# A change to a kernel

A Trainium2 kernel in raw Bass for eight cores. Each change is traced through the code before it is run; then its result is given, and at the end why.

## The reference

~~~python
import numpy as np
import jax
import jax.numpy as jnp
def _softmax(x, axis=-1):
    return jax.nn.softmax(x, axis=axis)
def _gelu(x):
    return jax.nn.gelu(x, approximate=True)
def _silu(x):
    return jax.nn.silu(x)
def _sigmoid(x):
    return jax.nn.sigmoid(x)
def _layernorm(x, axis=-1, eps=1e-5):
    m = jnp.mean(x, axis=axis, keepdims=True)
    v = jnp.var(x, axis=axis, keepdims=True)
    return (x - m) / jnp.sqrt(v + eps)
def _scatter_add(tgt, idx, src, axis=0):
    return tgt.at[idx].add(src)
def _segment_sum(src, seg, n):
    return jax.ops.segment_sum(src, seg, n)
kernel_name = 'mk_recurrent_d1_jaxref_1024_3e0338'
def setup_inputs(seed: int = 0):
    np.random.seed(seed)
    _w = jnp.asarray
    def _L0_attn_setup():
        import jax, jax.numpy as jnp
        import numpy as np
        B, S, D = (8, 2048, 1024)
        key = jax.random.key(seed)
        k1, k2, k3, k4 = jax.random.split(key, 4)
        return {'hidden_states': jax.random.normal(k1, (B, S, D), dtype=jnp.float32), 'w_dec_attn': jax.random.normal(k2, (D, D), dtype=jnp.float32), 'w_out': jax.random.normal(k3, (D, 2 * D), dtype=jnp.float32) * 0.02, 'b_out': jnp.zeros((D,), dtype=jnp.float32)}
    _L0_attn_in = _L0_attn_setup()
    def _L0_ffn_setup():
        import jax, jax.numpy as jnp
        import numpy as np
        HIDDEN = 1024
        INTER = 4096
        N_EXPERTS = 8
        TOP_K = 2
        INIT_STD = 0.02
        key = jax.random.key(seed)
        ks = jax.random.split(key, 6)
        x = jax.random.normal(ks[0], (2, 1024, HIDDEN), dtype=jnp.float32)
        Wg = jax.random.normal(ks[1], (N_EXPERTS, HIDDEN), dtype=jnp.float32) * INIT_STD
        W1 = jax.random.normal(ks[2], (N_EXPERTS, HIDDEN, INTER), dtype=jnp.float32) * INIT_STD
        b1 = jnp.zeros((N_EXPERTS, INTER), dtype=jnp.float32)
        W2 = jax.random.normal(ks[3], (N_EXPERTS, INTER, HIDDEN), dtype=jnp.float32) * INIT_STD
        b2 = jnp.zeros((N_EXPERTS, HIDDEN), dtype=jnp.float32)
        return {'x': x, 'Wg': Wg, 'W1': W1, 'b1': b1, 'W2': W2, 'b2': b2}
    _L0_ffn_in = _L0_ffn_setup()
    _d = {
        "L0_attn_hidden_states": _L0_attn_in["hidden_states"],
        "L0_attn_w_dec_attn": _L0_attn_in["w_dec_attn"],
        "L0_attn_w_out": _L0_attn_in["w_out"],
        "L0_attn_b_out": _L0_attn_in["b_out"],
        "L0_ffn_Wg": _L0_ffn_in["Wg"],
        "L0_ffn_W1": _L0_ffn_in["W1"],
        "L0_ffn_b1": _L0_ffn_in["b1"],
        "L0_ffn_W2": _L0_ffn_in["W2"],
        "L0_ffn_b2": _L0_ffn_in["b2"],
    }
    _x0 = _d["L0_attn_hidden_states"]
    _d["L0_attn_hidden_states"] = jax.random.normal(jax.random.fold_in(jax.random.key(seed), 1), (2, 8192, 1024), dtype=_x0.dtype)
    del _x0
    return _d
def reference(L0_attn_hidden_states, L0_attn_w_dec_attn, L0_attn_w_out, L0_attn_b_out, L0_ffn_Wg, L0_ffn_W1, L0_ffn_b1, L0_ffn_W2, L0_ffn_b2):
    def _L0_attn_ref(hidden_states, w_dec_attn, w_out, b_out):
        import jax, jax.numpy as jnp
        import numpy as np
        B, S, D = (8, 2048, 1024)
        b, s, d = hidden_states.shape
        q = hidden_states @ w_dec_attn
        scores = jnp.einsum('bid,bjd->bij', q, hidden_states)
        i_idx = jnp.arange(s)[:, None]
        j_idx = jnp.arange(s)[None, :]
        mask = j_idx < i_idx
        mask = mask.at[0, 0].set(True)
        attn = jax.nn.softmax(jnp.where(mask, scores, -jnp.inf), axis=-1)
        context = jnp.einsum('bij,bjd->bid', attn, hidden_states)
        combined = jnp.concatenate([hidden_states, context], axis=-1)
        out = jnp.tanh(combined @ w_out.T + b_out)
        return out
    def _L0_ffn_ref(x, Wg, W1, b1, W2, b2):
        import jax, jax.numpy as jnp
        import numpy as np
        HIDDEN = 1024
        INTER = 4096
        N_EXPERTS = 8
        TOP_K = 2
        INIT_STD = 0.02
        orig_shape = x.shape
        xt = x.reshape(-1, HIDDEN)
        T = xt.shape[0]
        logits = xt @ Wg.T
        topk_logits, topk_idx = jax.lax.top_k(logits, TOP_K)
        w = jax.nn.softmax(topk_logits, axis=-1)
        rows = jnp.arange(T)[:, None]
        gates = jnp.zeros((T, N_EXPERTS), xt.dtype).at[rows, topk_idx].add(w)
        h = jnp.einsum('th,ehi->tei', xt, W1) + b1
        h = jax.nn.gelu(h, approximate=False)
        o = jnp.einsum('tei,eih->teh', h, W2) + b2
        y = jnp.einsum('te,teh->th', gates, o)
        return y.reshape(orig_shape)
    x = L0_attn_hidden_states
    xn = _layernorm(x, axis=-1)
    s = _L0_attn_ref(xn, L0_attn_w_dec_attn, L0_attn_w_out, L0_attn_b_out)
    g = _silu(_L0_ffn_ref(xn, L0_ffn_Wg, L0_ffn_W1, L0_ffn_b1, L0_ffn_W2, L0_ffn_b2))
    x = x + s * g
    return x
~~~

## The kernel

This version passes the check below. Parts that the changes do not touch are left out, as marked.

~~~python
from contextlib import ExitStack
import numpy as np
import ml_dtypes
import concourse.bass as bass
import concourse.mybir as mybir
from concourse.bass_utils import run_bass_kernel_spmd
F32 = mybir.dt.float32
BF16 = mybir.dt.bfloat16
I32 = mybir.dt.int32
U8 = mybir.dt.uint8
AF = mybir.ActivationFunctionType
ALU = mybir.AluOpType
AX = mybir.AxisListType
D = 1024
NE = 8
S = 8192
TQ = 2048
# ... lines 18 to 30 stand in the diff
def n_chunks(u):
    c2, qt = UNITS[u]
    return 1 if qt == 2 * c2 else 2
def is_last(u):
    c2, qt = UNITS[u]
    return qt // 2 == c2
def key_tiles(u):
    c2, qt = UNITS[u]
# ... lines 39 to 41 left out
    return [16 + (c2 + 1) * 8 + i for i in range(8) if i * (nun - 2) // 8 == u - PAIR_U0[c2]]
def build_nc():
    nc = bass.Bass("TRN2", target_bir_lowering=False)
    def din(name, shape, dt=F32):
        return nc.dram_tensor(name, shape, dt, kind="ExternalInput").ap()
    def scratch(name, shape, dt=BF16):
        return nc.dram_tensor(name, shape, dt, kind="Internal").ap()
    d_xq, d_xk = din("xq", [TQ, D]), din("xk", [S, D])
# ... lines 50 to 56 stand in the diff
    d_cf = din("cnst_f", [128, 320])
    d_y = nc.dram_tensor("y", [TQ, D], F32, kind="ExternalOutput").ap()
    d_xs, d_os = scratch("x_sorted", [NSLOT, D]), scratch("o_sorted", [NSLOT, D])
    d_xT, d_ctx = scratch("xT_own", [128, NQT * D]), scratch("ctx_own", [TQ, D])
    d_gT = scratch("gates_T", [NE, TQ])
    with ExitStack() as stack:
        e = stack.enter_context
        def sem(name):
            return e(nc.semaphore(name))
        rA = e(nc.sbuf_tensor("rA", [128, 32 * KB], U8))
        rB = e(nc.sbuf_tensor("rB", [128, 32 * KB], U8))
        rC = e(nc.sbuf_tensor("rC", [128, 64 * KB], U8))
        rD = e(nc.sbuf_tensor("rD", [128, 64 * KB], U8))
        idb = e(nc.sbuf_tensor("idb", [128, 128], BF16))
        cb = e(nc.sbuf_tensor("cb", [128, 256], BF16))
        cf = e(nc.sbuf_tensor("cf", [128, 64], F32))
        masks = e(nc.sbuf_tensor("masks_sb", [128, 1024], BF16))
        wgT = e(nc.sbuf_tensor("wgT", [128, 64], BF16))
        stats = e(nc.sbuf_tensor("stats", [128, 64], F32))
# ... lines 76 to 79 left out
        pbuf = e(nc.sbuf_tensor("pbuf", [128, 2 * 1024], BF16))
        ptb = e(nc.sbuf_tensor("ptb", [128, 1024], BF16))
        cnb = e(nc.sbuf_tensor("cnb", [128, 1024], BF16))
        slot1 = e(nc.sbuf_tensor("slot1", [128, 16], I32))
# ... lines 84 to 92 stand in the diff
        q_fm = part(rB, 0, 32 * KB, BF16)
        wout = part(rB, 0, 32 * KB, BF16)
        ctx = part(rC, 0, 64 * KB, F32)
# ... lines 96 to 147 stand in the diff
        t_cT, t_out, t_yb = sem("t_cT"), sem("t_out"), sem("t_yb")
        v_step, v_zero, v_var, v_xT = sem("v_step"), sem("v_zero"), sem("v_var"), sem("v_xT")
        v_mask, v_gd, v_gate, v_cnt, v_gT, v_slot, v_widx = (
            sem(n) for n in ("v_mask", "v_gd", "v_gate", "v_cnt", "v_gT", "v_slot", "v_widx"))
        v_nm, v_cx, v_cn = sem("v_nm"), sem("v_cx"), sem("v_cn")
        v_o, v_cT, v_y, v_out = sem("v_o"), sem("v_cT"), sem("v_y"), sem("v_out")
        a_step, a_xn, a_q, a_ge = sem("a_step"), sem("a_xn"), sem("a_q"), sem("a_ge")
        a_e, a_p, a_h, a_ta, a_si = sem("a_e"), sem("a_p"), sem("a_h"), sem("a_ta"), sem("a_si")
        block = e(nc.Block())
# ... lines 157 to 166 stand in the diff
            for i in range(1, 4):
                load_x(i)
            sp.dma_start(out=cb[:, :], in_=d_cb).then_inc(l_c, 16)
            for i in range(2):
                sp.dma_start(out=masks[:, i * 512:(i + 1) * 512], in_=d_mask[i]).then_inc(l_c, 16)
            sp.dma_start(out=cf_r, in_=d_cf[:, 64:320]).then_inc(l_c, 16)
            for i in range(4, 16):
                load_x(i)
            sp.wait_ge(v_zero, 1)
# ... lines 176 to 185 stand in the diff
            sp.dma_start(out=d_xT, in_=xT).then_inc(o_sp, 16)
            sp.wait_ge(v_gT, 1)
            sp.dma_start(out=d_gT, in_=gT_st[0:8, :]).then_inc(o_gT, 16)
            sp.wait_ge(t_q, 32)
            sp.wait_ge(t_lg, 16)
            sp.wait_ge(o_sp, 16)
            for u in range(NU):
                if u == 0:
                    for i in key_tiles(0) + key_tiles(1):
                        load_x(i)
                if u + 2 < NU:
                    for i in key_tiles(u + 2):
                        load_x(i)
                if is_last(u):
                    qt = UNITS[u][1]
                    sp.wait_ge(v_cn, qt + 1)
                    sp.dma_start(out=d_ctx[qt * 128:(qt + 1) * 128, :], in_=cnb[:, :]).then_inc(o_ctx, 16)
            def load_xg(b):
                if b >= 2:
                    sp.wait_ge(t_h, 32 * (b - 1))
# ... lines 206 to 245 stand in the diff
            g.wait_ge(v_slot, 2)
            g.wait_ge(o_fill, 6 * 16)
            for tt in range(NQT):
                for sl in (slot1, slot2):
                    g.indirect_dma_start(
                        out=d_xs, out_offset=bass.IndirectOffsetOnAxis(ap=sl[:, tt:tt + 1], axis=0),
                        in_=xn_tm[:, tt * 1024:(tt + 1) * 1024], in_offset=None,
                        bounds_check=last_slot).then_inc(o_sc, 16)
            g.wait_ge(v_widx, 2)
            g.wait_ge(t_q, 32)
            g.wait_ge(t_lg, 16)
            g.wait_ge(o_sp, 16)
            for b in range(NB):
                if b >= 2:
                    g.wait_ge(a_h, 32 * (b - 1))
                g.indirect_dma_start(
                    out=b1s[:, (b % 2) * 32:(b % 2 + 1) * 32], out_offset=None, in_=d_b1,
# ... lines 263 to 305 stand in the diff
                else:
                    src = ktm[(i - 16) // 4 % 4][:, (i % 4) * 1024:(i % 4 + 1) * 1024]
                bank = TK[i % 2] if i < 24 else psK
                if i >= 24:
                    t.wait_ge(v_xT, i)
                for fc in range(8):
                    x = t.transpose(bank[:, fc * 128:(fc + 1) * 128], src[:, fc * 128:(fc + 1) * 128], idb[:, :])
                x.then_inc(t_xT, 1)
            t.wait_ge(l_c, 6 * 16)
            for i in range(4):
                turn(i)
            t.wait_ge(l_wdec, 8 * 16)
            for n in range(32):
                ts, fcp = divmod(n, 8)
                if fcp == 0:
                    t.wait_ge(v_xT, 4 * ts + 4)
# ... lines 322 to 331 left out
                elif n < 16:
                    if n == 12:
                        t.wait_ge(l_wg, 16)
                    for qt in range(4 * (n - 12), 4 * (n - 12) + 4):
                        t.wait_ge(v_xT, qt + 1)
# ... lines 337 to 341 left out
                elif n == 18:
# ... lines 343 to 345 left out
                    t.matmul(psX[:, 512:640], ones, mask, start=True, stop=True).then_inc(t_rt, 1)
# ... lines 347 to 355 left out
            def scores(u, c):
# ... lines 357 to 359 left out
                if c == 0:
                    t.wait_ge(v_xT, 16 + 8 * (c2 + 1))
# ... lines 362 to 378 left out
            def pv(u):
# ... lines 380 to 392 left out
                x.then_inc(t_pv, 1)
# ... lines 394 to 396 left out
            for u in range(NU):
                new = key_tiles(u - 1) if u else []
                if u + 1 < NU:
                    scores(u + 1, 0)
                turn_p(u)
                for i in new[0:1]:
                    turn(i)
                if u + 1 < NU:
                    scores(u + 1, 1)
                for i in new[1:2]:
                    turn(i)
                pv(u)
                for i in new[2:]:
                    turn(i)
# ... lines 411 to 419 stand in the diff
                    elif m == 0:
# ... lines 421 to 427 stand in the diff
                    t.wait_ge(v_o, b * NTT)
# ... lines 429 to 443 stand in the diff
                            x.then_inc(t_o, 1)
                    if ich % 2 == 1:
# ... lines 446 to 458 stand in the diff
            t.wait_ge(l_wo, 16 * 16)
            t.wait_ge(l_fc, 2 * 16)
            t.wait_ge(l_gT, 16)
            t.wait_ge(v_o, NB * NTT)
            for qt in range(NQT):
                sl = qt % 2
                if qt >= 2:
                    t.wait_ge(a_ta, qt - 1)
                if qt + 1 < NQT:
                    turn_c(qt + 1)
                if qt:
                    t.wait_ge(v_y, 2 * qt - 1)
                for dh in range(2):
                    x = t.matmul(psX[:, dh * 512:(dh + 1) * 512], f_gT[0:8, qt * 128:(qt + 1) * 128],
                                 f_b2[0:8, dh * 512:(dh + 1) * 512], start=True, stop=True)
                x.then_inc(t_yb, 1)
# ... lines 475 to 481 stand in the diff
                                     lhs[:, fc * 128:(fc + 1) * 128],
                                     wout[:, (src * 8 + fc) * 1024 + dh * 512:(src * 8 + fc) * 1024 + (dh + 1) * 512],
                                     start=(src == 0 and fc == 0), stop=False)
                for dh in range(2):
                    x = t.matmul(psS[:, sl * 1024 + dh * 512: sl * 1024 + (dh + 1) * 512], ones[0:1, :],
                                 f_bo[0:1, dh * 512:(dh + 1) * 512], start=False, stop=True)
                x.then_inc(t_out, 1)
        @block.vector
        def _(v):
            steps = [0]
            def step(inst):
                inst.then_inc(v_step, 1)
                steps[0] += 1
# ... lines 495 to 505 stand in the diff
                v.wait_ge(t_xT, i + 1)
                if i < 24:
                    bank = TK[i % 2]
                else:
                    bank = psK
                if i < 16:
                    v.tensor_copy(xT[:, i * 1024:(i + 1) * 1024], bank[:, :]).then_inc(v_xT, 1)
                else:
                    dst = kfm[(i - 16) // 4 % 4].rearrange("p (c n) -> p c n", c=8)
                    v.tensor_copy(dst[:, :, (i % 4) * 128:(i % 4 + 1) * 128],
                                  bank[:, :].rearrange("p (c n) -> p c n", c=8)).then_inc(v_xT, 1)
            v.memset(zero[:, :], 0.0).then_inc(v_zero, 1)
            step(v.memset(alpha[:, :], 0.0))
            v.wait_ge(l_c, 6 * 16)
            for i in range(NQT):
                stat(i)
                if i >= 2:
                    evac(i - 2)
            evac(NQT - 2)
            evac(NQT - 1)
            def arr(k):
                return rt[:, k * 128:(k + 1) * 128]
            def te(a):
                return a.rearrange("p (t e) -> p t e", e=8)
            def by_t(a):
                return a.unsqueeze(2).to_broadcast([128, 16, 8])
            L, eq, oh1, L2, oh2, pos, cnt, incl, base = (arr(k) for k in range(9))
            col = rt[:, 1280:1536]
            m1, r1, m2, r2, d12, ex = (col[:, k * 16:(k + 1) * 16] for k in range(6))
# ... lines 535 to 541 stand in the diff
            v.wait_ge(t_lg, 16)
            step(v.tensor_copy(L, psX[:, 0:128]))
            def choose(src, m, r, oh):
                step(v.reduce_max(m, te(src), axis=AX.X))
                step(v.tensor_tensor(te(eq), te(src), by_t(m), ALU.is_ge))
                step(v.tensor_tensor(eq, eq, tie, ALU.mult))
                step(v.reduce_max(r, te(eq), axis=AX.X))
                step(v.tensor_tensor(te(oh), te(eq), by_t(r), ALU.is_equal))
            choose(L, m1, r1, oh1)
            step(v.scalar_tensor_tensor(L2, oh1, -1.0e30, L, ALU.mult, ALU.add))
            choose(L2, m2, r2, oh2)
            v.tensor_tensor(mask_b, oh1, oh2, ALU.add).then_inc(v_mask, 1)
# ... lines 554 to 557 left out
            step(v.tensor_tensor(g2, ex, g1, ALU.mult))
            step(v.tensor_tensor(te(eq), te(oh1), by_t(g1), ALU.mult))
            step(v.tensor_tensor(te(L2), te(oh2), by_t(g2), ALU.mult))
            v.tensor_tensor(gate_b, eq, L2, ALU.add).then_inc(v_gate, 1)
# ... lines 562 to 568 left out
            step(v.tensor_tensor(w3, n_e.to_broadcast([128, 8, NTHR]),
                                 thr.unsqueeze(1).to_broadcast([128, 8, NTHR]), ALU.is_gt))
            step(v.reduce_sum(nblk, w3, axis=AX.X))
            step(v.tensor_tensor_scan(bend, tie[:, 7:8].to_broadcast([128, 8]), nblk, 0.0, ALU.mult, ALU.add))
            step(v.tensor_tensor(bsta, bend, nblk, ALU.subtract))
            step(v.scalar_tensor_tensor(base.rearrange(et, t=16), bsta.unsqueeze(2).to_broadcast([128, 8, 16]),
                                        float(BT), base.rearrange(et, t=16), ALU.mult, ALU.add))
            v.tensor_tensor(te(pos), base.rearrange("p (e t) -> p t e", t=16), te(psX[:, 0:128]),
                            ALU.add).then_inc(v_cnt, 1)
            v.wait_ge(v_cnt, 1)
            for oh, s_f, s_i in ((oh1, s1f, slot1), (oh2, s2f, slot2)):
                step(v.tensor_tensor(eq, oh, pos, ALU.mult))
                step(v.reduce_sum(s_f, te(eq), axis=AX.X))
                v.tensor_copy(s_i[:, :], s_f).then_inc(v_slot, 1)
            w4 = wide[:, 0:8 * NB].rearrange("p (b e) -> p b e", e=8)
            step(v.tensor_tensor(w4, bend.unsqueeze(1).to_broadcast([128, NB, 8]),
# ... lines 585 to 596 stand in the diff
                stat(i)
                if i >= 18:
                    evac(i - 2)
            evac(22)
            evac(23)
            def softmax(u):
                c2, qt = UNITS[u]
                k = qt * 8 + c2
                sc = psS[:, (u % 2) * 1024:(u % 2) * 1024 + 512 * n_chunks(u)]
                v.wait_ge(t_s, u + 1)
                if is_last(u):
                    dg = sc[:, 512 * (n_chunks(u) - 1):512 * n_chunks(u)]
                    step(v.tensor_tensor(dg, dg, masks[:, 0:512] if qt == 0 else masks[:, 512:1024], ALU.add))
# ... lines 610 to 613 left out
                else:
                    v.scalar_tensor_tensor(nm[:, k:k + 1], mx, -1.0, nm[:, k - 1:k], ALU.mult, ALU.min).then_inc(v_nm, 1)
            def rescale(u):
# ... lines 617 to 619 left out
                v.wait_ge(t_pv, u + 1)
                if c2 == 0:
                    if qt == 4:
                        v.wait_ge(t_q, 32)
                    elif qt == 8:
                        v.wait_ge(o_sc, 32 * 16)
                    v.tensor_copy(c_t, psX[:, :]).then_inc(v_cx, 1)
                else:
                    v.scalar_tensor_tensor(c_t, c_t, alpha[:, k:k + 1], psX[:, :], ALU.mult, ALU.add).then_inc(v_cx, 1)
                if is_last(u):
                    step(v.tensor_tensor_scan(lsum[:, 0:c2 + 1], alpha[:, qt * 8:k + 1], rsum[:, qt * 8:k + 1], 0.0,
                                              ALU.mult, ALU.add))
                    step(v.reciprocal(lsum[:, 8:9], lsum[:, c2:c2 + 1]))
                    v.wait_ge(v_cx, u + 1)
                    if qt:
                        v.wait_ge(o_ctx, 16 * qt)
                    else:
                        v.wait_ge(o_fill, 6 * 16)
                    v.tensor_scalar_mul(cnb[:, :], c_t, lsum[:, 8:9]).then_inc(v_cn, 1)
            v.wait_ge(l_c, 6 * 16)
            softmax(0)
            for u in range(NU):
                new = key_tiles(u - 1) if u else []
                for i in new[0:1]:
                    evac(i)
                if u + 1 < NU:
# ... lines 646 to 653 left out
            for b in range(NB):
                for k in range(NTT):
                    n = b * NTT + k
                    if k < NTT - 1:
# ... lines 658 to 666 stand in the diff
                if qt >= 2:
                    v.wait_ge(t_out, qt - 1)
                else:
                    v.wait_ge(t_w, NB * 16)
# ... lines 671 to 692 stand in the diff
            def step(inst):
                inst.then_inc(a_step, 1)
                steps[0] += 1
                s.wait_ge(a_step, steps[0])
            def norm(i):
                so = (i % 4) * 16
                var, neg, nb = stats[:, so + 13:so + 14], stats[:, so + 12:so + 13], stats[:, so + 14:so + 15]
                s.wait_ge(v_var, i + 1)
                step(s.activation(var, var, AF.Ln, bias=eps))
                step(s.activation(var, var, AF.Exp, scale=-0.5))
                step(s.activation(nb, neg, AF.Identity, scale=var))
                if i < 16:
                    dst = xn_tm[:, i * 1024:(i + 1) * 1024]
                else:
                    dst = ktm[(i - 16) // 4 % 4][:, (i % 4) * 1024:(i % 4 + 1) * 1024]
                    if i == 28:
# ... lines 709 to 715 stand in the diff
            for n in range(32):
                ts, fcp = divmod(n, 8)
                if n < 10:
                    norm(6 + n)
                s.wait_ge(t_q, n + 1)
                s.copy(q_fm[:, fcp * 2048 + ts * 512: fcp * 2048 + (ts + 1) * 512],
                       psS[:, (n % 4) * 512:(n % 4 + 1) * 512]).then_inc(a_q, 1)
                if n == 17:
                    s.wait_ge(v_gd, 1)
                    s.activation(rt[:, 1360:1376], rt[:, 1344:1360], AF.Exp).then_inc(a_ge, 1)
                if 22 <= n < 30:
                    norm(16 + n - 22)
            def softmax(u):
# ... lines 729 to 736 left out
                s.activation(pbuf[:, (u % 2) * 1024:(u % 2) * 1024 + w], psS[:, (u % 2) * 1024:(u % 2) * 1024 + w],
                             AF.Exp, bias=nm[:, k:k + 1], accum_out=rsum[:, k:k + 1]).then_inc(a_e, 1)
            def copy_p(u):
                w = 512 * n_chunks(u)
                s.wait_ge(t_p, u + 1)
                if u:
                    s.wait_ge(t_pv, u)
# ... lines 744 to 751 left out
            for b in range(NB):
                s.wait_ge(l_b1[b % 2], 16 * (b // 2 + 1))
                if b:
                    s.wait_ge(t_w, b * 16)
                else:
                    s.wait_ge(v_cn, NQT)
                for ich in range(32):
                    s.wait_ge(t_h, b * 32 + ich + 1)
                    s.activation(h_sb[:, ich * BT:(ich + 1) * BT], HB[ich % 2][:, 0:BT], AF.Gelu,
                                 bias=b1s[:, (b % 2) * 32 + ich:(b % 2) * 32 + ich + 1]).then_inc(a_h, 1)
            s.wait_ge(t_w, NB * 16)
            for qt in range(NQT):
                sl = qt % 2
                s.wait_ge(t_out, qt + 1)
                if qt >= 2:
                    s.wait_ge(v_out, qt - 1)
                s.activation(f_th[sl], psS[:, sl * 1024:(sl + 1) * 1024], AF.Tanh).then_inc(a_ta, 1)
                s.wait_ge(v_y, 2 * qt + 2)
                s.activation(f_sg[sl], f_y[sl], AF.Silu).then_inc(a_si, 1)
    return nc
# ... lines 772 to 783 stand in the diff
    cf[:, 64:192] = (np.arange(128) % 16 != 0)
    cf[:, 192:320] = 8 - np.arange(128) % 8
    shared = {
        "w_dec": arr("L0_attn_w_dec_attn").reshape(8, 128, D),
# ... lines 788 to 797 stand in the diff
        "cnst_bf": np.concatenate([
            np.triu(np.ones((128, 128), dtype=np.float32), k=1),
            np.ones((128, 128), dtype=np.float32)], axis=1).astype(ml_dtypes.bfloat16),
        "cnst_f": cf,
    }
    in_maps = []
    i, j = np.arange(128)[:, None], np.arange(512)[None, :]
    for core in range(8):
        s, m = core // 4, core % 4
        allow = np.broadcast_to(j < m * 128 + i, (2, 128, 512)).copy()
# ... lines 808 to 810 left out
        im["xk"] = np.ascontiguousarray(x[s])
        im["xq"] = np.ascontiguousarray(x[s].reshape(16, 4, 128, D)[:, m]).reshape(TQ, D)
        im["masks"] = np.where(allow, np.float32(0.0), np.float32(NEG)).astype(ml_dtypes.bfloat16)
# ... lines 814 to 827 left out
~~~

## The check

Each version is built for the chip and then run in the instruction-level simulator with its race detector on. The run must end, and the outputs must be finite and agree with the reference within bounds. A version can fail by a data race, a semaphore race, a deadlock, NaN or inf, wrong values, a read of memory that it has not written, or a refusal by the build. The simulator fills memory that was never written with NaN and refuses most reads of bytes that still belong to an earlier tile. The race detector takes semaphore waits and drains, with what follows from them, as order. Queue order serves between TensorE's matmuls and transposes, except in the row-tile case below; on another engine it does not order a compute instruction's write after an earlier compute instruction's read, whatever the distance. It also counts as data races, when nothing orders them, two engines on one PSUM bank and 32-partition quadrant, reads included; two matmuls from different row tiles of one tiling mode into one bank and quadrant; and two Pool instructions in which different Q7 cores both read or both write the same 16 partitions, the cores being counted from each operand's start partition. A wait on an engine's compute instruction covers its earlier compute instructions. Most reads of SBUF or PSUM bytes last written under another tensor's name are refused, padding included.

## Change 1, to the kernel above

~~~diff
--- before.py
+++ after.py
@@ -18,13 +18,13 @@
 NQT = 16
 NEG = -3.0e38
 KB = 1024
-BT = 384
+BT = 256
 NTT = BT // 128
 NB = (2 * TQ - NE) // BT + NE
 NSLOT = NB * BT
 NTHR = -(-TQ // BT)
-RING = 24
 NPC = 32
+NWROW = NE * 16 * 128
 UNITS = [(c2, qt) for c2 in range(8) for qt in range(2 * c2, NQT)]
 NU = len(UNITS)
 PAIR_U0 = [min(u for u in range(NU) if UNITS[u][0] == c) for c in range(8)] + [NU]
@@ -50,7 +50,7 @@
     d_mask = din("masks", [2, 128, 512], BF16)
     d_wdec, d_wout = din("w_dec", [8, 128, D]), din("w_out", [16, 128, D])
     d_bout, d_wg = din("b_out", [1, D]), din("WgT", [128, 64])
-    d_w1, d_w2 = din("W1r", [NE * 16 * 128, 2048]), din("W2r", [NE * 16 * 128, 2048])
+    d_w1, d_w2 = din("W1r", [NWROW + 128, 2048]), din("W2r", [NWROW + 128, 2048])
     d_b1, d_b2 = din("b1r", [NE * 128, 32]), din("b2", [NE, D])
     d_idb = din("ident_bf", [128, 128], BF16)
     d_cb = din("cnst_bf", [128, 256], BF16)
@@ -84,9 +84,9 @@
         slot2 = e(nc.sbuf_tensor("slot2", [128, 16], I32))
         widx = e(nc.sbuf_tensor("widx", [128, NB * 16], I32))
         b1idx = e(nc.sbuf_tensor("b1idx", [128, NB], I32))
+        zero = cnb
         gw = e(nc.sbuf_tensor("gw", [128, 32], F32))
         b1s = e(nc.sbuf_tensor("b1s", [128, 64], F32))
-        zero = cnb
         def part(r, lo, size, dt):
             return r[:, lo:lo + size].bitcast(dt)
         xT = part(rA, 0, 32 * KB, BF16)
@@ -96,52 +96,55 @@
         wdec = part(rC, 16 * KB, 16 * KB, BF16)
         xn_tm = part(rC, 32 * KB, 32 * KB, BF16)
         h_sb = part(rC, 0, 64 * BT, BF16)
-        xg = [part(rC, 24 * KB + i * 16 * BT, 16 * BT, BF16) for i in range(2)]
-        ost = [part(rC, 36 * KB + i * 2 * KB, 2 * KB, BF16) for i in range(6)]
-        f_x = [part(rC, 48 * KB + i * 4 * KB, 4 * KB, F32) for i in range(2)]
-        f_xT = [part(rC, 56 * KB + i * 2 * KB, 2 * KB, BF16) for i in range(2)]
-        f_ctx = [part(rC, 60 * KB + i * 2 * KB, 2 * KB, BF16) for i in range(2)]
+        xg = [part(rA, 12 * KB, 4 * KB, BF16), part(rC, 16 * KB, 4 * KB, BF16)]
+        ost = [part(rC, 20 * KB + i * 2 * KB, 2 * KB, BF16) for i in range(4)]
         kfm = [part(rD, i * 16 * KB, 8 * KB, BF16) for i in range(4)]
         ktm = [part(rD, i * 16 * KB + 8 * KB, 8 * KB, BF16) for i in range(4)]
         rt = part(rD, 32 * KB, 8 * KB, F32)
         gT_st = part(rD, 56 * KB, 4 * KB, BF16)
-        xst0 = [part(rD, 40 * KB + i * 4 * KB, 4 * KB, F32) for i in range(4)]
-        xst1 = [part(rA, 16 * KB + i * 4 * KB, 4 * KB, F32) for i in range(4)]
-        ring = [part(rA, i * 4 * KB, 4 * KB, BF16) for i in range(8)]
+        xst = [part(rD, 40 * KB + i * 4 * KB, 4 * KB, F32) for i in range(4)]
+        xst += [part(rA, i * 4 * KB, 4 * KB, F32) for i in range(3)]
+        ring = [part(rA, (16 + i * 4) * KB, 4 * KB, BF16) for i in range(4)]
+        ring += [part(rC, (28 + i * 4) * KB, 4 * KB, BF16) for i in range(5)]
         ring += [part(rD, i * 4 * KB, 4 * KB, BF16) for i in range(16)]
-        f_o1 = [part(rA, i * 2 * KB, 2 * KB, BF16) for i in range(2)]
-        f_o2 = [part(rA, 4 * KB + i * 2 * KB, 2 * KB, BF16) for i in range(2)]
-        f_cT = [part(rA, 8 * KB + i * 2 * KB, 2 * KB, BF16) for i in range(2)]
-        f_th = [part(rA, 12 * KB + i * 2 * KB, 2 * KB, BF16) for i in range(2)]
-        f_sg = [part(rA, 16 * KB + i * 2 * KB, 2 * KB, BF16) for i in range(2)]
-        f_y = [part(rA, 20 * KB + i * 4 * KB, 4 * KB, F32) for i in range(2)]
-        f_gT = part(rD, 0, 4 * KB, BF16)
-        f_b2 = part(rD, 4 * KB, 2 * KB, BF16)
-        f_bo = part(rD, 6 * KB, 2 * KB, BF16)
+        ring += [part(rC, (48 + i * 4) * KB, 4 * KB, BF16) for i in range(4)]
+        ring += [part(rA, i * 4 * KB, 4 * KB, BF16) for i in range(3)]
+        f_x = [part(rD, i * 4 * KB, 4 * KB, F32) for i in range(4)]
+        f_xT = [part(rD, (16 + i * 2) * KB, 2 * KB, BF16) for i in range(4)]
+        f_ctx = [part(rA, (16 + i * 2) * KB, 2 * KB, BF16) for i in range(4)]
+        f_cT = [part(rA, (24 + i * 2) * KB, 2 * KB, BF16) for i in range(2)]
+        f_gT = part(rA, 28 * KB, 4 * KB, BF16)
+        f_y = [part(rC, (28 + i * 4) * KB, 4 * KB, F32) for i in range(2)]
+        f_th = [part(rC, (36 + i * 2) * KB, 2 * KB, BF16) for i in range(2)]
+        f_sg = [part(rC, (40 + i * 2) * KB, 2 * KB, BF16) for i in range(2)]
+        f_b2, f_bo = part(rC, 44 * KB, 2 * KB, BF16), part(rC, 46 * KB, 2 * KB, BF16)
+        f_o1 = [part(rD, (28 + i * 2) * KB, 2 * KB, BF16) for i in range(4)]
+        f_o2 = [part(rD, (36 + i * 2) * KB, 2 * KB, BF16) for i in range(4)]
         tri, ones = cb[:, 0:128], cb[:, 128:256]
         eps, mp1 = cf[:, 0:1], cf[:, 2:4]
         pidx, pcol = cf[:, 8:24], cf[:, 1:2]
         thr, bnum = cf[:, 24:24 + NTHR], cf[:, 40:40 + NB]
         cf_r = part(rD, 60 * KB, KB, F32)
         rst, tie = cf_r[:, 0:128], cf_r[:, 128:256]
-        def xst(i):
-            return (xst0 if i < 24 else xst1)[i % 4]
+        def xs_at(i):
+            return (i % 4, i // 4 + 1) if i < 24 else (4 + (i - 24) % 3, (i - 24) // 3 + 1)
         psS = e(nc.psum_tensor("psS", [128, 2048], F32))
         psX = e(nc.psum_tensor("psX", [128, 1024], F32))
         psT = e(nc.psum_tensor("psT", [128, 1024], BF16))
         psK = e(nc.psum_tensor("psK", [128, 1024], BF16))
         TK = [psT, psK]
         HB = [psT[:, :].bitcast(F32), psK[:, :].bitcast(F32)]
-        psO = [psS[:, 0:1024], psS[:, 1024:2048], psX[:, :]]
+        psO = [psS[:, 0:1024], psS[:, 1024:2048]]
         l_c, l_wg, l_wdec = sem("l_c"), sem("l_wg"), sem("l_wdec")
-        l_x = [sem(f"l_x{i}") for i in range(4)]
-        l_w = [sem(f"l_w{i}") for i in range(RING)]
+        l_x = [sem(f"l_x{i}") for i in range(7)]
+        l_w = [sem(f"l_w{i}") for i in range(NPC)]
         l_xg, l_b1 = [sem("l_xg0"), sem("l_xg1")], [sem("l_b10"), sem("l_b11")]
         l_wo, l_fc, l_gT = sem("l_wo"), sem("l_fc"), sem("l_gT")
-        l_f, l_o = [sem("l_f0"), sem("l_f1")], [sem("l_o0"), sem("l_o1")]
+        l_f = [sem(f"l_f{i}") for i in range(4)]
+        l_fx, l_o = [sem(f"l_fx{i}") for i in range(4)], [sem(f"l_o{i}") for i in range(4)]
         o_fill, o_sc, o_sp, o_gT, o_ctx = (sem(n) for n in ("o_fill", "o_sc", "o_sp", "o_gT", "o_ctx"))
-        o_os = [sem(f"o_os{i}") for i in range(6)]
-        o_y = [sem("o_y0"), sem("o_y1")]
+        o_os = [sem(f"o_os{i}") for i in range(4)]
+        o_y = [sem(f"o_y{i}") for i in range(4)]
         t_xT, t_q, t_lg, t_rt, t_gT = (sem(n) for n in ("t_xT", "t_q", "t_lg", "t_rt", "t_gT"))
         t_s, t_p, t_pv = sem("t_s"), sem("t_p"), sem("t_pv")
         t_h, t_w, t_o = sem("t_h"), sem("t_w"), sem("t_o")
@@ -157,10 +160,11 @@
         @block.sync
         def _(sp):
             def load_x(i):
-                if i >= 4:
-                    sp.wait_ge(a_xn, i - 3)
+                sl, turn = xs_at(i)
+                if turn > 1:
+                    sp.wait_ge(a_xn, i - 3 if i < 24 else i - 2)
                 src = d_xq[i * 128:(i + 1) * 128, :] if i < 16 else d_xk[(i - 16) * 128:(i - 15) * 128, :]
-                sp.dma_start(out=xst(i), in_=src).then_inc(l_x[i % 4], 16)
+                sp.dma_start(out=xst[sl], in_=src).then_inc(l_x[sl], 16)
             load_x(0)
             sp.dma_start(out=cf[:, :], in_=d_cf[:, 0:64]).then_inc(l_c, 16)
             sp.dma_start(out=idb[:, :], in_=d_idb).then_inc(l_c, 16)
@@ -176,10 +180,11 @@
             nr = NSLOT // 128
             xs3 = d_xs.rearrange("(p r) d -> p r d", p=128)
             for i in range(6):
-                load_x(16 + i)
                 lo, hi = nr * i // 6, nr * (i + 1) // 6
                 sp.dma_start(out=xs3[:, lo:hi, :],
                              in_=zero[:, :].unsqueeze(1).to_broadcast([128, hi - lo, 1024])).then_inc(o_fill, 16)
+            for i in range(16, 22):
+                load_x(i)
             load_x(22)
             load_x(23)
             sp.wait_ge(v_xT, 16)
@@ -206,40 +211,46 @@
                 sp.dma_start_transpose(out=xg[b % 2].rearrange("p (c n) -> p c n", c=8),
                                        in_=d_xs[b * BT:(b + 1) * BT, :]).then_inc(l_xg[b % 2], 16)
             def load_f(qt):
-                sl = qt % 2
-                sp.dma_start(out=f_x[sl], in_=d_xq[qt * 128:(qt + 1) * 128, :]).then_inc(l_f[sl], 16)
+                sl = qt % 4
                 sp.dma_start(out=f_xT[sl], in_=d_xT[:, qt * 1024:(qt + 1) * 1024]).then_inc(l_f[sl], 16)
                 sp.dma_start(out=f_ctx[sl], in_=d_ctx[qt * 128:(qt + 1) * 128, :]).then_inc(l_f[sl], 16)
-            sp.wait_ge(v_cn, NQT)
+            def load_fx(qt):
+                sp.dma_start(out=f_x[qt % 4], in_=d_xq[qt * 128:(qt + 1) * 128, :]).then_inc(l_fx[qt % 4], 16)
             sp.wait_ge(o_sc, 32 * 16)
             load_xg(0)
+            sp.wait_ge(v_cn, NQT)
             load_xg(1)
             for b in range(NB):
                 if b + 2 < NB:
                     load_xg(b + 2)
-                if b == NB - 2:
+                if b == NB - 1:
+                    sp.wait_ge(t_h, NB * 32)
                     sp.wait_ge(o_ctx, NQT * 16)
-                    load_f(0)
-                    load_f(1)
+                    sp.wait_ge(o_gT, 16)
+                    sp.dma_start(out=f_gT[0:8, :], in_=d_gT).then_inc(l_gT, 16)
+                    for qt in range(4):
+                        load_f(qt)
+                    for qt in range(4):
+                        load_fx(qt)
                 for k in range(NTT):
                     n = b * NTT + k
                     sp.wait_ge(v_o, n + 1)
-                    sp.dma_start(out=d_os[n * 128:(n + 1) * 128, :], in_=ost[n % 6]).then_inc(o_os[n % 6], 16)
-            sp.wait_ge(t_w, NB * 16)
-            sp.wait_ge(o_gT, 16)
-            sp.dma_start(out=f_gT[0:8, :], in_=d_gT).then_inc(l_gT, 16)
+                    sp.dma_start(out=d_os[n * 128:(n + 1) * 128, :], in_=ost[n % 4]).then_inc(o_os[n % 4], 16)
             for qt in range(NQT):
-                sl = qt % 2
+                sl = qt % 4
+                if qt >= 1 and qt + 3 < NQT:
+                    sp.wait_ge(o_y[(qt - 1) % 4], 16 * ((qt - 1) // 4 + 1))
+                    load_fx(qt + 3)
+                if qt + 4 < NQT:
+                    sp.wait_ge(t_out, qt + 1)
+                    load_f(qt + 4)
                 sp.wait_ge(v_out, qt + 1)
                 sp.dma_start(out=d_y[qt * 128:(qt + 1) * 128, :], in_=f_x[sl]).then_inc(o_y[sl], 16)
-                if qt + 2 < NQT:
-                    sp.wait_ge(o_y[sl], 16 * (qt // 2 + 1))
-                    load_f(qt + 2)
-            sp.wait_ge(o_y[0], 16 * 8)
-            sp.wait_ge(o_y[1], 16 * 8)
+            for sl in range(4):
+                sp.wait_ge(o_y[sl], 16 * 4)
         @block.gpsimd
         def _(g):
-            last_slot, last_w, last_b1 = g.to_reg(NSLOT - 1), g.to_reg(NE * 16 * 128 - 1), g.to_reg(NE * 128 - 1)
+            last_slot, last_w, last_b1 = g.to_reg(NSLOT - 1), g.to_reg(NWROW - 1), g.to_reg(NE * 128 - 1)
             g.dma_start(out=wgT[:, :], in_=d_wg).then_inc(l_wg, 16)
             for fc in range(8):
                 g.dma_start(out=wdec[:, fc * 1024:(fc + 1) * 1024], in_=d_wdec[fc]).then_inc(l_wdec, 16)
@@ -263,43 +274,48 @@
                     in_offset=bass.IndirectOffsetOnAxis(ap=b1idx[:, b:b + 1], axis=0),
                     bounds_check=last_b1).then_inc(l_b1[b % 2], 16)
                 for k in range(NPC):
-                    n = b * NPC + k
-                    if n == 4:
-                        g.wait_ge(a_xn, 80)
-                        g.wait_ge(t_pv, NU)
-                    if n >= RING:
-                        b0, k0 = divmod(n - RING, NPC)
-                        if k0 < 16:
-                            g.wait_ge(t_h, b0 * 32 + 2 * k0 + 2)
-                        else:
-                            g.wait_ge(t_w, b0 * 16 + k0 - 15)
-                    src = d_w1 if k < 16 else d_w2
+                    if b == 0:
+                        if k == 4:
+                            g.wait_ge(v_cn, 12)
+                        elif k == 9:
+                            g.wait_ge(t_pv, PAIR_U0[7])
+                        elif k == 17:
+                            g.wait_ge(t_pv, NU)
+                        elif k == 25:
+                            g.wait_ge(v_cn, NQT)
+                        elif k == 29:
+                            g.wait_ge(a_xn, 80)
+                    elif k < 16:
+                        g.wait_ge(t_h, (b - 1) * 32 + 2 * k + 2)
+                    else:
+                        g.wait_ge(t_w, (b - 1) * 16 + k - 15)
                     j = b * 16 + k % 16
                     g.indirect_dma_start(
-                        out=ring[n % RING], out_offset=None, in_=src,
+                        out=ring[k], out_offset=None, in_=d_w1 if k < 16 else d_w2,
                         in_offset=bass.IndirectOffsetOnAxis(ap=widx[:, j:j + 1], axis=0),
-                        bounds_check=last_w).then_inc(l_w[n % RING], 16)
+                        bounds_check=last_w, oob_is_err=False).then_inc(l_w[k], 16)
                 if b == 1:
                     for fc in range(16):
                         g.dma_start(out=wout[:, fc * 1024:(fc + 1) * 1024], in_=d_wout[fc]).then_inc(l_wo, 16)
-            g.wait_ge(t_w, NB * 16)
+            g.wait_ge(t_h, NB * 32)
             g.dma_start(out=f_b2[0:8, :], in_=d_b2).then_inc(l_fc, 16)
             g.dma_start(out=f_bo[0:1, :], in_=d_bout).then_inc(l_fc, 16)
-            for i in range(6):
-                g.wait_ge(o_os[i], 16 * (NB * NTT // 6))
+            g.wait_ge(t_w, NB * 16)
+            for i in range(4):
+                g.wait_ge(o_os[i], 16 * len(range(i, NB * NTT, 4)))
             for qt in range(NQT):
-                if qt >= 2:
-                    g.wait_ge(v_y, 2 * (qt - 1))
+                if qt >= 4:
+                    g.wait_ge(v_y, 2 * (qt - 3))
                 for sl, dst in ((slot1, f_o1), (slot2, f_o2)):
                     g.indirect_dma_start(
-                        out=dst[qt % 2], out_offset=None, in_=d_os,
+                        out=dst[qt % 4], out_offset=None, in_=d_os,
                         in_offset=bass.IndirectOffsetOnAxis(ap=sl[:, qt:qt + 1], axis=0),
-                        bounds_check=last_slot).then_inc(l_o[qt % 2], 16)
+                        bounds_check=last_slot).then_inc(l_o[qt % 4], 16)
         @block.tensor
         def _(t):
             def turn(i):
                 t.wait_ge(a_xn, i + 1)
-                if i >= 2:
+                if 2 <= i < 24:
                     t.wait_ge(v_xT, i - 1)
                 if i < 16:
                     src = xn_tm[:, i * 1024:(i + 1) * 1024]
@@ -411,9 +427,9 @@
             for b in range(NB):
                 t.wait_ge(l_xg[b % 2], 16 * (b // 2 + 1))
                 for ich in range(32):
-                    n = b * NPC + ich // 2
+                    n = ich // 2
                     if ich % 2 == 0:
-                        t.wait_ge(l_w[n % RING], 16 * (n // RING + 1))
+                        t.wait_ge(l_w[n], 16 * (b + 1))
                     m = b * 32 + ich
                     if m >= 2:
                         t.wait_ge(a_h, m - 1)
@@ -421,7 +437,7 @@
                         t.wait_ge(a_p, NU)
                     for fc in range(8):
                         x = t.matmul(HB[ich % 2][:, 0:BT],
-                                     ring[n % RING][:, fc * 256 + (ich % 2) * 128: fc * 256 + (ich % 2 + 1) * 128],
+                                     ring[n][:, fc * 256 + (ich % 2) * 128: fc * 256 + (ich % 2 + 1) * 128],
                                      xg[b % 2][:, fc * BT:(fc + 1) * BT], start=(fc == 0), stop=(fc == 7))
                     x.then_inc(t_h, 1)
                 if b:
@@ -429,15 +445,15 @@
                 else:
                     t.wait_ge(v_cx, NU)
                 for ich in range(32):
-                    n = b * NPC + 16 + ich // 2
+                    n = 16 + ich // 2
                     if ich % 2 == 0:
-                        t.wait_ge(l_w[n % RING], 16 * (n // RING + 1))
+                        t.wait_ge(l_w[n], 16 * (b + 1))
                     t.wait_ge(a_h, b * 32 + ich + 1)
                     for k in range(NTT):
                         for dh in range(2):
                             x = t.matmul(psO[k][:, dh * 512:(dh + 1) * 512],
                                          h_sb[:, ich * BT + k * 128: ich * BT + (k + 1) * 128],
-                                         ring[n % RING][:, (ich % 2) * 1024 + dh * 512:
+                                         ring[n][:, (ich % 2) * 1024 + dh * 512:
                                                         (ich % 2) * 1024 + (dh + 1) * 512],
                                          start=(ich == 0), stop=(ich == 31))
                         if ich == 31 and k < NTT - 1:
@@ -446,13 +462,13 @@
                         x.then_inc(t_w, 1)
             def turn_c(qt):
                 sl = qt % 2
-                t.wait_ge(l_f[sl], 48 * (qt // 2 + 1))
+                t.wait_ge(l_f[qt % 4], 32 * (qt // 4 + 1))
                 if qt >= 2:
                     t.wait_ge(v_cT, qt - 1)
                 else:
                     t.wait_ge(a_h, NB * 32)
                 for fc in range(8):
-                    x = t.transpose(TK[sl][:, fc * 128:(fc + 1) * 128], f_ctx[sl][:, fc * 128:(fc + 1) * 128],
+                    x = t.transpose(TK[sl][:, fc * 128:(fc + 1) * 128], f_ctx[qt % 4][:, fc * 128:(fc + 1) * 128],
                                     idb[:, :])
                 x.then_inc(t_cT, 1)
             turn_c(0)
@@ -475,7 +491,7 @@
                 for src in range(2):
                     if src:
                         t.wait_ge(v_cT, qt + 1)
-                    lhs = f_cT[sl] if src else f_xT[sl]
+                    lhs = f_cT[sl] if src else f_xT[qt % 4]
                     for fc in range(8):
                         for dh in range(2):
                             t.matmul(psS[:, sl * 1024 + dh * 512: sl * 1024 + (dh + 1) * 512],
@@ -495,11 +511,12 @@
                 v.wait_ge(v_step, steps[0])
             def stat(i):
                 so = (i % 4) * 16
-                v.wait_ge(l_x[i % 4], 16 * (i // 4 + 1))
+                sl, turn = xs_at(i)
+                v.wait_ge(l_x[sl], 16 * turn)
                 if i >= 4:
                     v.wait_ge(a_xn, i - 3)
-                step(v.bn_stats(stats[:, so:so + 6], xst(i)[:, 0:512]))
-                step(v.bn_stats(stats[:, so + 6:so + 12], xst(i)[:, 512:1024]))
+                step(v.bn_stats(stats[:, so:so + 6], xst[xs_at(i)[0]][:, 0:512]))
+                step(v.bn_stats(stats[:, so + 6:so + 12], xst[xs_at(i)[0]][:, 512:1024]))
                 step(v.bn_aggr(stats[:, so + 12:so + 14], stats[:, so:so + 12]))
                 v.tensor_tensor(stats[:, so + 12:so + 14], stats[:, so + 12:so + 14], mp1, ALU.mult).then_inc(v_var, 1)
             def evac(i):
@@ -535,7 +552,7 @@
             s1f, s2f = col[:, 96:112], col[:, 112:128]
             nblk, bend, bsta = col[:, 128:136], col[:, 136:144], col[:, 144:152]
             ebf = col[:, 160:160 + NB]
-            wide = rt[:, 1536:1536 + 288]
+            wide = rt[:, 1536:1920]
             mask_b = rt[:, 1920:1984].bitcast(BF16)
             gate_b = rt[:, 1984:2048].bitcast(BF16)
             g1, g2 = gw[:, 0:16], gw[:, 16:32]
@@ -585,12 +602,15 @@
                                  bnum.unsqueeze(2).to_broadcast([128, NB, 8]), ALU.is_le))
             step(v.reduce_sum(ebf, w4, axis=AX.X))
             step(v.tensor_scalar_min(ebf, ebf, 7.0))
+            step(v.scalar_tensor_tensor(col[:, 192:192 + NB], ebf, 128.0, pcol.to_broadcast([128, NB]), ALU.mult, ALU.add))
+            v.tensor_copy(b1idx[:, :], col[:, 192:192 + NB]).then_inc(v_widx, 1)
+            same = col[:, 224:224 + NB - 1]
+            step(v.tensor_tensor(same, ebf[:, 1:NB], ebf[:, 0:NB - 1], ALU.is_equal))
+            step(v.scalar_tensor_tensor(ebf[:, 1:NB], same, 8.0, ebf[:, 1:NB], ALU.mult, ALU.add))
             w5 = wide[:, 0:16 * NB].rearrange("p (b j) -> p b j", j=16)
             step(v.scalar_tensor_tensor(w5, ebf.unsqueeze(2).to_broadcast([128, NB, 16]), 2048.0,
                                         pidx.unsqueeze(1).to_broadcast([128, NB, 16]), ALU.mult, ALU.add))
-            v.tensor_copy(widx[:, :], wide[:, 0:16 * NB]).then_inc(v_widx, 1)
-            step(v.scalar_tensor_tensor(col[:, 192:192 + NB], ebf, 128.0, pcol.to_broadcast([128, NB]), ALU.mult, ALU.add))
-            v.tensor_copy(b1idx[:, :], col[:, 192:192 + NB]).then_inc(v_widx, 1)
+            v.tensor_scalar_min(widx[:, :], wide[:, 0:16 * NB], cf[:, 4:5]).then_inc(v_widx, 1)
             v.wait_ge(t_gT, 1)
             v.tensor_copy(gT_st[0:8, :], psX[0:8, :].bitcast(BF16)).then_inc(v_gT, 1)
             for i in range(16, 24):
@@ -658,9 +678,9 @@
                         v.wait_ge(t_o, b * (NTT - 1) + k + 1)
                     else:
                         v.wait_ge(t_w, (b + 1) * 16)
-                    if n >= 6:
-                        v.wait_ge(o_os[n % 6], 16 * (n // 6))
-                    v.tensor_copy(ost[n % 6], psO[k]).then_inc(v_o, 1)
+                    if n >= 4:
+                        v.wait_ge(o_os[n % 4], 16 * (n // 4))
+                    v.tensor_copy(ost[n % 4], psO[k]).then_inc(v_o, 1)
             def evac_c(qt):
                 sl = qt % 2
                 v.wait_ge(t_cT, qt + 1)
@@ -671,22 +691,22 @@
                 v.tensor_copy(f_cT[sl], TK[sl][:, :]).then_inc(v_cT, 1)
             evac_c(0)
             for qt in range(NQT):
-                sl = qt % 2
+                sl, sf = qt % 2, qt % 4
                 if qt + 1 < NQT:
                     evac_c(qt + 1)
                 v.wait_ge(t_yb, qt + 1)
-                v.wait_ge(l_o[sl], 32 * (qt // 2 + 1))
+                v.wait_ge(l_o[sf], 32 * (qt // 4 + 1))
                 if qt >= 2:
                     v.wait_ge(a_si, qt - 1)
-                v.scalar_tensor_tensor(f_y[sl], f_o1[sl], gw[:, qt:qt + 1], psX[:, :], ALU.mult, ALU.add).then_inc(v_y, 1)
+                v.scalar_tensor_tensor(f_y[sl], f_o1[sf], gw[:, qt:qt + 1], psX[:, :], ALU.mult, ALU.add).then_inc(v_y, 1)
                 v.wait_ge(v_y, 2 * qt + 1)
-                v.scalar_tensor_tensor(f_y[sl], f_o2[sl], gw[:, 16 + qt:17 + qt], f_y[sl],
+                v.scalar_tensor_tensor(f_y[sl], f_o2[sf], gw[:, 16 + qt:17 + qt], f_y[sl],
                                        ALU.mult, ALU.add).then_inc(v_y, 1)
                 v.wait_ge(a_ta, qt + 1)
                 v.wait_ge(a_si, qt + 1)
                 step(v.tensor_tensor(f_th[sl], f_th[sl], f_sg[sl], ALU.mult))
-                v.wait_ge(l_f[sl], 48 * (qt // 2 + 1))
-                v.tensor_tensor(f_x[sl], f_x[sl], f_th[sl], ALU.add).then_inc(v_out, 1)
+                v.wait_ge(l_fx[sf], 16 * (qt // 4 + 1))
+                v.tensor_tensor(f_x[sf], f_x[sf], f_th[sl], ALU.add).then_inc(v_out, 1)
         @block.scalar
         def _(s):
             steps = [0]
@@ -709,7 +729,7 @@
                         s.wait_ge(o_gT, 16)
                     if i >= 48:
                         s.wait_ge(t_pv, PAIR_U0[(i - 16) // 8 - 1])
-                s.activation(dst, xst(i), AF.Identity, scale=var, bias=nb).then_inc(a_xn, 1)
+                s.activation(dst, xst[xs_at(i)[0]], AF.Identity, scale=var, bias=nb).then_inc(a_xn, 1)
             s.wait_ge(l_c, 6 * 16)
             for i in range(6):
                 norm(i)
@@ -772,12 +792,17 @@
 def _host_inputs(inputs):
     def arr(name):
         return np.ascontiguousarray(np.asarray(inputs[name]), dtype=np.float32)
+    def rows(w):
+        out = np.zeros((NWROW + 128, 2048), dtype=np.float32)
+        out[:NWROW] = w.reshape(NWROW, 2048)
+        return out
     x = arr("L0_attn_hidden_states")
     p = np.arange(128, dtype=np.float32)
     cf = np.zeros((128, 320), dtype=np.float32)
     cf[:, 0] = 1e-5
     cf[:, 1] = p
     cf[:, 2:4] = [-1.0, 1.0]
+    cf[:, 4] = NWROW + p
     cf[:, 8:24] = np.arange(16)[None, :] * 128 + p[:, None]
     cf[:, 24:24 + NTHR] = np.arange(NTHR) * BT
     cf[:, 40:40 + NB] = np.arange(NB)
@@ -788,10 +813,8 @@
         "w_out": np.ascontiguousarray(arr("L0_attn_w_out").T).reshape(16, 128, D),
         "b_out": arr("L0_attn_b_out").reshape(1, D),
         "WgT": np.ascontiguousarray(arr("L0_ffn_Wg").T.reshape(8, 128, 8).transpose(1, 0, 2)).reshape(128, 64),
-        "W1r": np.ascontiguousarray(arr("L0_ffn_W1").reshape(8, 8, 128, 16, 256).transpose(0, 3, 2, 1, 4)
-                                    ).reshape(NE * 16 * 128, 2048),
-        "W2r": np.ascontiguousarray(arr("L0_ffn_W2").reshape(8, 16, 2, 128, 1024).transpose(0, 1, 3, 2, 4)
-                                    ).reshape(NE * 16 * 128, 2048),
+        "W1r": rows(arr("L0_ffn_W1").reshape(8, 8, 128, 16, 256).transpose(0, 3, 2, 1, 4)),
+        "W2r": rows(arr("L0_ffn_W2").reshape(8, 16, 2, 128, 1024).transpose(0, 1, 3, 2, 4)),
         "b1r": np.ascontiguousarray(arr("L0_ffn_b1").reshape(8, 32, 128).transpose(0, 2, 1)).reshape(NE * 128, 32),
         "b2": arr("L0_ffn_b2"),
         "ident_bf": np.eye(128, dtype=ml_dtypes.bfloat16),
~~~

### Trace

1. Hunks in order.
- Constants: `BT` 384→256, so `NTT`=2, `NB`=4088//256+8=23, `NSLOT`=5888, `NTHR`=8; `RING` gone, `NWROW`=16384.
- `d_w1`, `d_w2` gain 128 rows.
- `zero` alias moved.
- Regions: `xg`, `ost` (4), seven `xst`, 32 `ring` slots, `f_*` re-placed in rA, rC, rD.
- `psO` has two members; `l_x` 7, `l_w` 32, `l_f`, `l_fx`, `l_o`, `o_y`, `o_os` 4 each.
- SP: `load_x` by `xs_at`, fills before loads 16–21, `load_xg(0)` earlier, tail loads and stores reordered.
- Pool: per-piece waits, `oob_is_err=False`, new tail.
- PE: `turn` wait, ring index, `l_f` counts, `f_*[qt % 4]`.
- DVE: `stat`, `wide`, repeated-expert index, `ost`, tail.
- ACT: `xst` index. Host: padded rows, `cf[:, 4]`.

2. Ring map: rA 16–32 KB holds 0–3, rC 28–48 holds 4–8, rD 0–64 holds 9–24, rC 48–64 holds 25–28, rA 0–12 holds 29–31; 4+5+16+4+3=32. At b=0, pieces 0–3 take old xT bytes after Pool's waits on `t_q` 32, `t_lg` 16 and `o_sp` 16. Pieces 4–8 cover ctx 7–11, and `g.wait_ge(v_cn, 12)` means tiles 0–11 are normalised, as `is_last` units come in rising qt. Pieces 9–16 cover kfm/ktm slots 0 and 1, last used by c2=6; `t_pv >= PAIR_U0[7]` ends those. Pieces 17–24 wait `t_pv` NU, 25–28 wait `v_cn` 16, 29–31 wait `a_xn` 80, past every xst read. First use is ordered throughout.

3. Ring reuse: piece k<16 of block b waits `t_h` at (b-1)*32+2k+2, the second matmul group on that piece. For k=16 the wait is `t_w` (b-1)*16+1, the first pair of W2. PE waits `l_w[n]` at 16*(b+1); each reissue follows a PE read that had waited the previous count. No mixed increments.

4. Are skipped loads correct? `same` marks ebf[b]==ebf[b-1], then 8 is added. For expert 0 repeated, the index is 8*2048+j*128+p ≥ 16384, and the minimum with `cf[:, 4]`=16384+p gives 16384+p, beyond `last_w`=16383, so the row is skipped. An unmarked index is at most 16383, below the cap. Slot k always holds piece k, so the kept bytes are the same expert's. Block 0 is never marked, so no slot starts unwritten. `same` is a separate array, so the in-place add reads original values. `b1idx` is computed before the add. The two `v_widx` increments are both awaited. `same` ends at column 246 of 256; `wide` holds 368 of 384; `bnum` ends at 63.

5. Blocks: 23 covers the worst expert split. Filled rows: nr=46 in six parts; Pool waits `o_fill` 96 before scattering.

6. xg: `xg[0]` at rA 12–16 loads after SP's `t_q`, `t_lg`, `o_sp` and `o_sc` waits. It touches no xst (0–12). `xg[1]` at rC 16–20 is ctx 4 and waits `v_cn` 16. Each is 16*256=4096 bytes. Reload of block b waits `t_h` 32*(b-1).

7. xst: i=27 reuses slot 4, last read by norm(24); the wait `a_xn` i-2=25 fits. Tiles 24–26 load with no `a_xn` wait. Can norm(24), writing ktm[2] at rD 40, race with norm(20), reading xst[0] there on the same ACT queue? `stat(24)` still waits `a_xn` 21, then `v_var` 25 gates norm(24). That holds for 25–27 likewise.

8. Three slots instead of four: does SP get stuck? Take c2=5, six units from u0, key-tile indices 0,1 | 2,3 | 4,5 | 6,7. SP iteration u0 loads indices 4,5 before storing ctx for unit u0. Index 5 now needs index 2 normalised, which belongs to `key_tiles(u0+1)`. `rescale(u0+1)` is also last and waits `o_ctx` for the unit u0 store. If DVE did `stat` for index 2 only after `rescale(u0+1)`, this would close a cycle; with four slots it needed index 1 only. Lines 646–653, holding that order, are left out. If stat comes ahead of rescale, as suits tiles handled while `pv(u)` runs, index 2's norm precedes the wait and SP continues. c2=6 has the same shape: its eighth load needs the fifth. Nothing printed shows the cycle.

9. PSUM: `psO` is psS banks 0–1 and 2–3. DVE reads k=0 after `t_o` b+1 while PE writes k=1 in other banks. PE's next W2 waits `v_o` b*NTT. For k=1 DVE waits `t_w` (b+1)*16. HB uses 256 of 512 columns.

10. ost: rC 20–28, slot n%4 waits `o_os` 16*(n//4); at n=45 that is 11*16 on slot 1. Final counts for 46 stores are 12,12,11,11, as `len(range(i, 46, 4))`. DVE's earlier ctx read in those bytes is ordered through `v_cn` 16 → ACT → `a_h` → PE → `t_o`.

11. Tail map: SP waits `t_h` 736, freeing pieces 0–15. f_ctx is rings 0–1, f_cT ring 2, f_gT ring 3, f_x rings 9–12, f_xT 13–14: all W1. f_b2 and f_bo (ring 8) are loaded by Pool after the same wait. f_o1/f_o2 at rD 28–44 are rings 16–19, W2 pieces, loaded after `t_w` 368 and all `o_os`. f_y, f_th, f_sg are rings 4–7. At b=22 SP's `t_h` wait stands ahead of stores 44, 45 only, and their ost slots' old stores are already issued, so nothing waits back on it.

12. Tail counts: `l_f` gets 32 per use, PE waits 32*(qt//4+1). load_f(qt+4) waits `t_out` qt+1, past both PE reads. load_fx(4) at qt=1 waits `o_y[0]` 16; at qt=12 tile 15 waits `o_y[3]` 48. `l_fx` 16*(qt//4+1) agrees. Pool reuse at qt=4 waits `v_y` 2, tile 0's second increment. `l_o` 32 per use; `o_y` ends at 64 each.

13. `turn` for i≥24 keeps `t.wait_ge(v_xT, i)`, stronger than the one removed. Loads 16–21 moved behind fills only delay.

14. Space: growth is 16*4*5+20=340 bytes. Printed tensors are 196608 for the regions plus 13740 for the small ones, 210348, with lines 76–79 left out. By use nm, alpha and rsum need 512 each and lsum about 64, giving about 211948 bytes (the SBUF page of the Trainium skill gives about 208 KiB usable). It fits, barely.

15. The printed lines show each reuse ordered. The riskiest new access is the kept ring data on a skipped gather, closed by `ring[k]` with per-piece waits. The leading remaining danger is a deadlock from three xst slots, resting on unseen DVE order. The forecast is a pass.

Verdict before the run: it passes the check (chance of passing: 68 in 100).

### Result

The version passed the check. It also gave the right result on a Trainium2 chip.

## Why change 1 passed

A near version produced NaN or inf:

~~~text
NonfiniteError: x_sorted has 39936 nan elements, 15.234375%
~~~

From that version to this one:

~~~diff
--- before.py
+++ after.py
@@ -85,4 +85,5 @@
         widx = e(nc.sbuf_tensor("widx", [128, NB * 16], I32))
         b1idx = e(nc.sbuf_tensor("b1idx", [128, NB], I32))
+        zero = cnb
         gw = e(nc.sbuf_tensor("gw", [128, 32], F32))
         b1s = e(nc.sbuf_tensor("b1s", [128, 64], F32))
@@ -142,5 +143,5 @@
         l_f = [sem(f"l_f{i}") for i in range(4)]
         l_fx, l_o = [sem(f"l_fx{i}") for i in range(4)], [sem(f"l_o{i}") for i in range(4)]
-        o_sc, o_sp, o_gT, o_ctx = (sem(n) for n in ("o_sc", "o_sp", "o_gT", "o_ctx"))
+        o_fill, o_sc, o_sp, o_gT, o_ctx = (sem(n) for n in ("o_fill", "o_sc", "o_sp", "o_gT", "o_ctx"))
         o_os = [sem(f"o_os{i}") for i in range(4)]
         o_y = [sem(f"o_y{i}") for i in range(4)]
@@ -149,5 +150,5 @@
         t_h, t_w, t_o = sem("t_h"), sem("t_w"), sem("t_o")
         t_cT, t_out, t_yb = sem("t_cT"), sem("t_out"), sem("t_yb")
-        v_step, v_var, v_xT = sem("v_step"), sem("v_var"), sem("v_xT")
+        v_step, v_zero, v_var, v_xT = sem("v_step"), sem("v_zero"), sem("v_var"), sem("v_xT")
         v_mask, v_gd, v_gate, v_cnt, v_gT, v_slot, v_widx = (
             sem(n) for n in ("v_mask", "v_gd", "v_gate", "v_cnt", "v_gT", "v_slot", "v_widx"))
@@ -176,4 +177,11 @@
             for i in range(4, 16):
                 load_x(i)
+            sp.wait_ge(v_zero, 1)
+            nr = NSLOT // 128
+            xs3 = d_xs.rearrange("(p r) d -> p r d", p=128)
+            for i in range(6):
+                lo, hi = nr * i // 6, nr * (i + 1) // 6
+                sp.dma_start(out=xs3[:, lo:hi, :],
+                             in_=zero[:, :].unsqueeze(1).to_broadcast([128, hi - lo, 1024])).then_inc(o_fill, 16)
             for i in range(16, 22):
                 load_x(i)
@@ -248,4 +256,5 @@
                 g.dma_start(out=wdec[:, fc * 1024:(fc + 1) * 1024], in_=d_wdec[fc]).then_inc(l_wdec, 16)
             g.wait_ge(v_slot, 2)
+            g.wait_ge(o_fill, 6 * 16)
             for tt in range(NQT):
                 for sl in (slot1, slot2):
@@ -523,4 +532,5 @@
                     v.tensor_copy(dst[:, :, (i % 4) * 128:(i % 4 + 1) * 128],
                                   bank[:, :].rearrange("p (c n) -> p c n", c=8)).then_inc(v_xT, 1)
+            v.memset(zero[:, :], 0.0).then_inc(v_zero, 1)
             step(v.memset(alpha[:, :], 0.0))
             v.wait_ge(l_c, 6 * 16)
@@ -644,4 +654,6 @@
                     if qt:
                         v.wait_ge(o_ctx, 16 * qt)
+                    else:
+                        v.wait_ge(o_fill, 6 * 16)
                     v.tensor_scalar_mul(cnb[:, :], c_t, lsum[:, 8:9]).then_inc(v_cn, 1)
             v.wait_ge(l_c, 6 * 16)
~~~

Each expert's rows are rounded up to whole blocks of 256. `NSLOT` is 23*256=5888, while the scatters write 16*2*128=4096 distinct rows, so 1792 rows of `x_sorted` get no token. `load_xg` still transposes whole blocks out of `d_xs`.

The line that keeps this right is `sp.dma_start(out=xs3[:, lo:hi, :], in_=zero...)`. Its bounds `nr * i // 6` with nr=46 cover all 46*128=5888 rows. Pool's `g.wait_ge(o_fill, 6 * 16)` puts the fill before the scatter, and SP's `o_sc` wait puts both before `load_xg(0)`. `zero` is `cnb`, so the first `tensor_scalar_mul(cnb...)` also waits `o_fill` 96.

The near version lacks the memset, the fill and these waits. Its message fits: 39936/1024=39 rows, and 39936/0.15234375=262144=256*1024, one block. The reader is likely the `dma_start_transpose` of a block with 39 padding rows; the message names no instruction.

The deciding rule is the check's: never-written memory is NaN. On a chip the near version was not run; each padding row stays in its own matmul column and output row, and the `slot1`/`slot2` gathers do not fetch it.

The trace in hindsight. Step 5 decided it, with the fill in six parts and Pool's `o_fill` wait at 96. It did not say that the padding rows would otherwise be NaN, nor mention the `cnb` wait, and step 15 named skipped gathers as the riskiest access instead.

Step 14 is false: "13740 for the small ones, 210348". The printed small tensors add up to 13724 bytes, so 210332 with the regions, and its estimate becomes 211932. Its sizes for nm, alpha, rsum and lsum were guesses over left-out lines.

Step 8 rested on left-out lines for the DVE order; the pass settles that the run ends with three xst slots, and that the build finds space.

To carry over. When a change alters the block size of a padded scatter buffer that is read in whole blocks, check that a fill covers every row under the new size, that the scatter waits for it, and that the fill's source is not overwritten first.
